# A change to a kernel

A Trainium2 kernel in raw Bass. Each change is traced through the code before it is run; then its result is given, and at the end why.

## The inputs

The reference program's inputs, by name, type and shape:

~~~text
L0_attn_x: float32 [16, 512, 128]
L0_attn_Wq: float32 [128, 128]
L0_attn_Wk: float32 [128, 128]
L0_attn_Wv: float32 [128, 128]
L0_ffn_gate_w: float32 [128, 8]
L0_ffn_gate_b: float32 [8]
L0_ffn_w1: float32 [8, 128, 512]
L0_ffn_b1: float32 [8, 512]
L0_ffn_w2: float32 [8, 512, 128]
L0_ffn_b2: float32 [8, 128]
L1_attn_W_qkv: float32 [384, 128]
L1_ffn_router_W: float32 [128, 8]
L1_ffn_router_b: float32 [8]
L1_ffn_W1: float32 [8, 128, 512]
L1_ffn_b1: float32 [8, 512]
L1_ffn_W2: float32 [8, 512, 128]
L1_ffn_b2: float32 [8, 128]
~~~

## The kernel

This version passes the check below. Parts that the changes do not touch are left out, as marked.

~~~python
from contextlib import ExitStack
import concourse.bass as bass
from concourse import mybir
P = 128
ALU = mybir.AluOpType
ACT = mybir.ActivationFunctionType
AX = mybir.AxisListType
F32 = mybir.dt.float32
F16 = mybir.dt.float16
I32 = mybir.dt.int32
U32 = mybir.dt.uint32
RSQRT_SEED = 0x5F3759DF
NEWTON = 3
def past(engine, sem, value):
    if not (isinstance(value, int) and value <= 0):
        engine.wait_ge(sem, value)
def in_pairs(engine, n, body, peeled=1):
    for b in range(2 * peeled):
        body(b, b // 2, b % 2)
    with engine.Fori(peeled, n // 2 - 1) as j:
# ... lines 21 to 24 left out
def within(b, n):
    return not isinstance(b, int) or 0 <= b < n
def build(nc, x_d, wq_d, wk_d, wv_d, gate_w, gate_b, ew1, eb1, ew2, eb2, wqkv_d, router_w, router_b,
          fw1, fb1, fw2, fb2, out_d):
    NB, TB, D = x_d.shape
    E, _, FF = ew1.shape
    NH = 16
    DH = D // NH
    K = TB // P
    NT = NB * K
    NU = NB // 2
    NJ = NU // 2
    KU = 2 * K
    KH = K // 2
    C = FF // P
# ... lines 40 to 46 stand in the diff
    MTP = MT + 1
    LN_EPS, L2_EPS, K_EPS = 1e-5, 1e-12, 1e-6
    QK_SCALE = float(D) ** -0.5
    KV_SCALE = float(DH) ** -0.5
# ... lines 51 to 63 stand in the diff
        w2_16 = sb("w2_16", [P, E, 2, C, D], F16)
        b1_rows = sb("b1_rows", [2 * E * C, P], F32)
        b1 = sb("b1", [P, 2, E, C], F32)
        b2_rows = sb("b2_rows", [2 * E, D], F32)
        b2_16 = sb("b2_16", [2 * E, 2, D], F16)
        b2 = sb("b2", [2, 2, E, D], F16)
        w_in = sb("w_in", [P, 2, 2, FF], F32)
# ... lines 71 to 78 left out
        xg = sb("xg", [P, RING, 2, RW], F32)
        wsmall = xg[:, :, :, :].rearrange("p s t n -> p (s t n)")[:, 0:6 * D].rearrange(
            "p (i n) -> p i n", i=6)
        m16 = sb("m16", [P, 2, D], F16)
        wv16 = sb("wv16", [P, 2, D], F16)
        wqkv16 = sb("wqkv16", [P, 2, 3 * D], F16)
# ... lines 85 to 91 stand in the diff
        nw_y = sb("nw_y", [P, 2 * KU], F32)
        nw_a = sb("nw_a", [P, 2 * KU], F32)
        shift = sb("shift", [P, 2 * KU], F32)
        lg = sb("lg", [P, NT, E], F32)
        best = sb("best", [P, NT], F32)
        expert = sb("expert", [P, NT], F32)
        second = sb("second", [P, NT // 2], F32)
        gate = sb("gate", [P, NT], F32)
        onehot = sb("onehot", [P, NT, E], F16)
        small = sb("small", [P, 8, E], F32)
        smalli = sb("smalli", [P, 2, E], I32)
        tile_expert = sb("tile_expert", [P, MTP], I32)
        pos = sb("pos", [P, NT], U32)
        token = sb("token", [P, NT], U32)
        tv = sb("tv", [P, 4 * 2 * TB // 2], F32)
        t16 = tv[:, 0:2 * TB].bitcast(F16).rearrange("p (b h n) -> p b h n", b=2, h=2)
        xnf = tv[:, :].rearrange("p (b k d) -> p b k d", b=2, k=KU)
        v16 = tv[:, 2 * TB:4 * TB].bitcast(F16).rearrange("p (b h k n) -> p b h k n", b=2, h=2, k=K)
        prob = sb("prob", [P, 2, TB], F32)
        pt16 = sb("pt16", [P, 2, 2, K, P], F16)
        nmax = sb("nmax", [P, K], F32)
        rsum = sb("rsum", [P, K], F32)
# ... lines 114 to 120 stand in the diff
        ks = sb("ks", [P, 1], F32)
        ss = sb("ss", [P, 2, 3, KH * 2 * NH], F32)
        half30 = sb("half30", [P, 1], F32)
        rdn = sb("rdn", [P, K, NH], F32)
        xgt = sb("xgt", [P, 2, 2, TS], F16)
        h32 = pt16[:, :, :, :, :].rearrange("p a b k n -> p (a b k n)").bitcast(F32).rearrange(
# ... lines 127 to 140 stand in the diff
        s_small = sem("s_small")
        s_b2 = sem("s_b2")
        s_x = [sem(f"s_x{p}") for p in range(2)]
# ... lines 144 to 157 stand in the diff
                ["under_top", "gate_e", "gate"]]
        L = [{n: sem(f"{n}_{l}") for n in NAMES + ONLY[l]} for l in range(2)]
        LIN = {n: sem(f"lin_{n}") for n in ["qkv", "sq_v", "step", "rstep", "rdn", "r0", "qn", "exp", "sp", "kv", "qt", "kvs",
                                            "qts", "out", "att"]}
        def xnt(b):
# ... lines 163 to 177 stand in the diff
            src = t[bass.ds(2 * u, 2)] if not isinstance(u, int) else t[2 * u:2 * u + 2]
            return src.rearrange("o (k p) d -> p (o k) d", p=P)
        def weights_high(engine, copy, l, e, j, p):
            def of(t):
                return t[:, bass.ds(e, 1)] if not isinstance(e, int) else t[:, e:e + 1]
            S = L[l]
            engine.wait_ge(S[f"w1_in{p}"], 16 * (j + 1))
            copy(of(w1_16)[:, :, 0, :], w_in[:, p, 0:1, :]).then_inc(S["w1_hi"], 1)
            engine.wait_ge(S[f"w2_in{p}"], 16 * (j + 1))
            copy(of(w2_16).rearrange("p o h c d -> p o h (c d)")[:, :, 0, :], w_in[:, p, 1:2, :]).then_inc(S["w2_hi"], 1)
        def experts_of(engine, first, n):
            src = (tile_expert[0:1, first:first + n] if isinstance(first, int)
                   else tile_expert[0:1, bass.ds(first, n)])
            _, values = nc.values_load_multi_w_load_instructions(
                src, engines=[engine.engine], min_val=0, max_val=E - 1,
                skip_runtime_bounds_check_because="the routing clamps them to the number of experts")
            return [bass.ds(value, 1) for value in values]
        block = ctx.enter_context(nc.Block())
        @block.sync
# ... lines 197 to 203 stand in the diff
                S = L[l]
                past(sp_, S["w1_lo"], e - 1)
                sp_.dma_start(w_in[:, p, 0, :], of(w1).rearrange("o d f -> d (o f)")).then_inc(S[f"w1_in{p}"], 16)
# ... lines 207 to 218 stand in the diff
                sp_.dma_start(wsmall[:, i, :], w).then_inc(s_small, 16)
            sp_.dma_start(wsmall[:, 3:6, :], wqkv_d.rearrange("(g o) d -> o g d", g=3)).then_inc(s_small, 16)
            for l, (w, b) in enumerate(((gate_w, gate_b), (router_w, router_b))):
                sp_.dma_start(rw32[:, l, :], w).then_inc(s_small, 16)
                sp_.dma_start(rbias[:, l, :], b.rearrange("(o e) -> o e", o=1).to_broadcast([P, E])).then_inc(s_small, 16)
            for l, b in enumerate((eb1, fb1)):
                sp_.dma_start(b1_rows[l * E * C:(l + 1) * E * C, :], b.rearrange("e (c p) -> (e c) p", p=P)).then_inc(
                    s_small, 16)
            for l, b in enumerate((eb2, fb2)):
                sp_.dma_start(b2_rows[l * E:l * E + E, :], b).then_inc(s_b2, 16)
            weights = (ew1, ew2)
            for u in range(2):
# ... lines 231 to 248 stand in the diff
            sp_.dma_start(b2[:, :, :, :], b2_d).then_inc(s_b2_in, 16)
            def experts(l):
                def rows(t, s):
                    part = t[bass.ds(s * TS, TS)] if not isinstance(s, int) else t[s * TS:s * TS + TS]
                    return part.rearrange("(t p) n -> p t n", p=P)
                def step(s, j, r):
                    past(sp_, L[l][f"st{r}"], 32 * j)
                    src = rows_d[l][bass.ds(s * TS, TS)] if not isinstance(s, int) else rows_d[l][s * TS:s * TS + TS]
                    sp_.dma_start(xg[:, r, :, :], src.rearrange("(t p) n -> p t n", p=P)).then_inc(
                        L[l][f"ld{r}"], 16)
                for i in range(8):
                    sp_.wait_ge(L[l][f"scat{i}"], 16 * NT // 8)
                for s in range(RING):
                    step(s, 0, s)
                with sp_.Fori(1, MT // RING) as j:
                    for r in range(RING):
                        step(RING * j + r, j, r)
                for s in range(MT // RING * RING, MT):
                    step(s, s // RING, s % RING)
                for r in range(RING):
                    sp_.wait_ge(L[l][f"st{r}"], 32 * len(range(r, MT, RING)))
            experts(0)
            weights = (fw1, fw2)
            for j in range(2):
                for p in range(2):
                    load_x(1, 2 * j + p, j, p)
            for e in range(2):
                load_expert(1, e, 0, e, *weights)
            with sp_.Fori(1, NJ - 1) as j:
                for p in range(2):
                    load_x(1, 2 * j + 2 + p, j + 1, p)
                for p in range(2):
                    load_expert(1, 2 * j + p, j, p, *weights)
            for p in range(2):
                load_expert(1, E - 2 + p, NJ - 1, p, *weights)
            experts(1)
# ... lines 285 to 299 stand in the diff
                   allow_small_or_imprecise_dtypes=True).then_inc(s_const, 1)
            g.iota(token[:].bitcast(I32), [[P, NT]], base=0, channel_multiplier=1).then_inc(s_const, 1)
            pool.wait_ge(s_const, 11)
            g.affine_select(out=ident32[:], in_=ident32[:], compare_op=ALU.not_equal, fill=1.0, base=0,
                            pattern=[[-1, P]], channel_multiplier=1).then_inc(s_const, 1)
            g.affine_select(out=before16[:], in_=ones16[:], compare_op=ALU.is_gt, fill=0.0, base=0,
                            pattern=[[1, P]], channel_multiplier=-1).then_inc(s_const, 1)
            hm = headmask[:, :].rearrange("p (h d) -> p h d", h=NH)
            g.affine_select(out=hm, in_=hm, compare_op=ALU.is_ge, fill=0.0, base=0,
                            pattern=[[-DH, NH], [0, DH]], channel_multiplier=1).then_inc(s_const, 1)
            g.affine_select(out=headcol[:], in_=headcol[:], compare_op=ALU.is_ge, fill=0.0, base=0,
                            pattern=[[-DH, NH]], channel_multiplier=1).then_inc(s_const, 1)
            pool.wait_ge(s_const, 15)
            g.affine_select(out=hm, in_=hm, compare_op=ALU.is_ge, fill=0.0, base=DH - 1,
                            pattern=[[DH, NH], [0, DH]], channel_multiplier=-1).then_inc(s_const, 1)
# ... lines 315 to 321 stand in the diff
                S = L[l]
                w1o = of(w1_16)
                w2o = of(w2_16).rearrange("p o h c d -> p o h (c d)")
                pool.wait_ge(S["w1_hi"], e + 1)
                g.tensor_tensor(w1o[:, :, 1, :], w_in[:, p, 0:1, :], w1o[:, :, 0, :], ALU.subtract).then_inc(
                    S["w1_lo"], 1)
                pool.wait_ge(S["w2_hi"], e + 1)
                g.tensor_tensor(w2o[:, :, 1, :], w_in[:, p, 1:2, :], w2o[:, :, 0, :], ALU.subtract).then_inc(
                    S["w2_lo"], 1)
            def norm_stage(l):
                S = L[l]
                def body(j):
                    if within(j - 1, NJ):
                        weights_low(l, 2 * j - 1, 1)
                    for p in range(2):
# ... lines 337 to 339 left out
                        g.tensor_tensor(hl[:, :, 1, :], xnf[:, p, :, :], hl[:, :, 0, :], ALU.subtract).then_inc(
                            S["lo"], 1)
                    weights_low(l, 2 * j, 0)
                for j in range(NJ):
                    body(j)
# ... lines 345 to 351 stand in the diff
                if l == 1:
                    pool.wait_ge(L[1]["gate"], 1)
                for t in range(NT):
                    if l == 0:
                        pool.wait_ge(L[0]["att"], t + 1)
                    else:
                        pool.wait_ge(LIN["att"], t // K + 1)
                    past(pool, L[l][f"scat{t % 8}"], 16 * (t // 8))
                    g.indirect_dma_start(rows_d[l][:, :], bass.IndirectOffsetOnAxis(pos[:, t:t + 1], 0),
# ... lines 361 to 375 stand in the diff
                experts(l)
        @block.scalar
        def _(act):
            a = nc.scalar
            def norm_stage(l):
                S = L[l]
# ... lines 382 to 388 stand in the diff
                                     bias=shift[:, n:n + 1]).then_inc(S["xn"], 1)
                def to_sbuf(u, p):
                    act.wait_ge(S["xt"], u + 1)
                    for i, b in enumerate((2 * u, 2 * u + 1)):
# ... lines 393 to 395 left out
                def body(j):
# ... lines 397 to 399 left out
                    if within(j - 1, NJ):
                        for p in range(2):
                            to_sbuf(2 * j - 2 + p, p)
                    if l == 1 and j < NJ - 1:
# ... lines 404 to 407 left out
                for j in range(NJ):
# ... lines 409 to 411 left out
                if l == 1:
                    experts_high(NJ - 1)
# ... lines 414 to 417 left out
            def attention():
# ... lines 419 to 431 left out
                def result(b, u, q):
                    act.wait_ge(S["rcp"], u + 1)
                    act.wait_ge(S["pv"], u + 1)
                    a.activation(att(b)[:, q, :], bank[:, 6, 0:D], ACT.Copy,
                                 scale=rden[:, q:q + 1]).then_inc(S["att"], 1)
# ... lines 437 to 439 left out
                def body(b, j, p):
                    for q in range(K):
                        u = K * b + q
                        if within(u - 2, NT):
                            result(b if q >= 2 else b - 1, u - 2, (q + 2) % K)
                        if within(u + 1, NT):
                            softmax_exp(u + 1, (q + 1) % K)
                        if q == 0 and within(b + 1, NB):
# ... lines 448 to 453 left out
                        if q == 2 and within(b + 1, NB):
                            v_high(b + 1, 1 - p)
                in_pairs(act, NB, body)
                result(NB - 1, NT - 2, 2)
                result(NB - 1, NT - 1, 3)
            def linear_attention():
# ... lines 460 to 469 left out
                def inv_norm(b, i):
# ... lines 471 to 473 left out
                    a.activation(r, ss[:, i, 0, :], ACT.Ln, scale=2.0 ** 30).then_inc(S["r0"], 1)
                    act.wait_ge(S["r0"], 3 * h + 1)
                    a.activation(r, r, ACT.Exp, scale=-0.5, bias=half30[:, 0:1]).then_inc(S["r0"], 1)
                    act.wait_ge(S["r0"], 3 * h + 2)
                    a.activation(ss[:, i, 2, :], r, ACT.Square).then_inc(S["r0"], 1)
                def softplus(b, i, p):
# ... lines 480 to 484 left out
                    a.activation(sp[:, p, KH * i:KH * i + KH, :], x, ACT.Ln, bias=1.0).then_inc(S["sp"], 1)
# ... lines 486 to 489 left out
                def body(b, j, p):
                    for i in range(2):
                        if within(b, NB):
                            inv_norm(b, i)
                        if i == 0 and within(b, NB):
                            front(b, 1, p)
                        if i == 1 and within(b + 1, NB):
                            front(b + 1, 0, 1 - p)
                        if i == 0 and within(b - 1, NB):
                            softplus(b - 1, 1, 1 - p)
                        if i == 1 and within(b, NB):
                            softplus(b, 0, p)
                        if i == 1 and within(b - 1, NB):
                            q_out(b - 1)
                front(0, 0, 0)
                in_pairs(act, NB, body)
                body(NB, 0, 0)
            def experts(l):
                S = L[l]
                def hidden(u, r, e):
                    for g in range(2):
                        act.wait_ge(S["up"], 2 * u + g + 1)
                        past(act, S["h_lo"], 2 * u - 1 + g)
                        for c in range(2):
                            n = 2 * g + c
                            a.activation(h32[:, g, c * TS:c * TS + TS],
                                         bank[:, 2 + 2 * (r % 2) + g, c * TS:c * TS + TS],
                                         ACT.Gelu if l == 0 else ACT.Relu,
                                         bias=b1[:, l, e, n:n + 1].rearrange("p o c -> p (o c)")).then_inc(S["h"], 1)
                        if g in HIGH_ON_ACT[l]:
                            past(act, S["down"], u - 1)
                            act.wait_ge(S["h"], 4 * u + 2 * g + 2)
                            a.activation(h16[:, r % 2, 0, 2 * g:2 * g + 2, :].rearrange("p c n -> p (c n)"),
                                         h32[:, g, :], ACT.Copy).then_inc(S["h_hi"], 1)
                def of_sum(u, r):
                    act.wait_ge(S["down"], u + 1)
                    past(act, S["y_v"], u - 1)
                    y = bank[:, 6 + r % 2, 0:2 * D].rearrange("p (t d) -> p t d", t=2)
                    if l == 0:
                        a.activation(act_y[:, r % 2, :, :], y, ACT.Tanh).then_inc(S["act_y"], 1)
# ... lines 530 to 536 stand in the diff
                e = experts_of(act, 0, TURN)
                for u in range(TURN):
                    hidden(u, u, e[u])
                    if u:
                        of_sum(u - 1, u - 1)
                with act.Fori(1, MT // TURN) as j:
# ... lines 543 to 559 left out
        def _(dve):
            v = nc.vector
            count = [0]
            def link(ins):
                count[0] += 1
                ins.then_inc(s_step, 1)
# ... lines 566 to 569 left out
            def small_weights():
# ... lines 571 to 575 left out
                link(v.tensor_scalar(wsmall[:, 0, :], bank[:, 4, 0:D], QK_SCALE, None, ALU.mult))
# ... lines 577 to 584 left out
                dve.wait_ge(s_prep_mm, 4)
                v.tensor_copy(b1[:, :, :, :].rearrange("p l e c -> p (l e c)"), bank[:, 7, 0:2 * E * C]).then_inc(s_prep, 1)
            def norm_stage(l):
                S = L[l]
                def statistics(j):
# ... lines 590 to 596 stand in the diff
                    dve.wait_ge(S["rstd"], NJ)
# ... lines 598 to 604 stand in the diff
                    if u < NU - 1:
                        dve.wait_ge(S["xn"], KU * (u + 1))
                    v.tensor_copy(unit_hl(u)[:, :, 0, :], xnf[:, p, :, :]).then_inc(S["hi"], 1)
                def body(j):
                    n = [0]
                    def step(ins, wait=True):
                        n[0] += 1
                        ins.then_inc(S["norm_step"], 1)
                        if wait:
                            dve.wait_ge(S["norm_step"], NORM_STEPS * j + n[0])
                    dve.wait_ge(S["stats"], 2 * KU * (j + 1))
                    for p in range(2):
                        for k in range(KU):
                            step(v.bn_aggr(mv[:, p, k, :], stats[:, p, k, :]), wait=p and k == KU - 1)
                    m = mv[:, :, :, :].rearrange("p a k t -> p (a k) t")
                    vv, y, w = nw_v[:], nw_y[:], nw_a[:]
                    past(dve, S["xn"], 2 * KU * j)
                    step(v.tensor_scalar(vv, m[:, :, 1], LN_EPS, None, ALU.add))
                    step(v.tensor_scalar(y.bitcast(I32), vv.bitcast(I32), -0.5, float(RSQRT_SEED), ALU.mult, ALU.add))
                    for _ in range(NEWTON):
                        step(v.tensor_tensor(w, y, y, ALU.mult))
                        step(v.scalar_tensor_tensor(out=w, in0=w, scalar=-0.5, in1=vv, op0=ALU.mult, op1=ALU.mult))
                        step(v.scalar_tensor_tensor(out=y, in0=w, scalar=1.5, in1=y, op0=ALU.add, op1=ALU.mult))
                    v.scalar_tensor_tensor(out=shift[:], in0=m[:, :, 0], scalar=-1.0, in1=y,
                                           op0=ALU.mult, op1=ALU.mult).then_inc(S["rstd"], 1)
# ... lines 630 to 632 left out
                    if within(j - 2, NJ):
                        for p in range(2):
                            keep_logits(2 * j - 4 + p, p)
                    if within(j + 1, NJ):
                        statistics(j + 1)
                    if j == NJ - 1:
# ... lines 639 to 645 left out
                def keep_logits(u, p):
                    dve.wait_ge(S["logits"], u + 1)
                    v.tensor_tensor(unit(lg, u), bank[:, 4 + p, 0:KU * E].rearrange("p (k e) -> p k e", k=KU),
                                    rbias[:, l, :].unsqueeze(1).to_broadcast([P, KU, E]), ALU.add).then_inc(S["lg"], 1)
                statistics(0)
                for j in range(NJ):
                    body(j)
                choose(l, 0)
                for u in range(NU - 4, NU):
# ... lines 655 to 660 stand in the diff
                values, one = lg[:, of, :], onehot[:, of, :]
                top_value, chosen = best[:, of], expert[:, of]
                mask = scratch[l][:, 0:NT // 2 * E].rearrange("p (t e) -> p t e", e=E)
                from_last_of_all = from_last[:].unsqueeze(1).to_broadcast(wide)
                def spread(t):
                    return t.unsqueeze(2).to_broadcast(wide)
                def top(out):
                    link(v.tensor_reduce(top_value, values, AX.X, ALU.max))
                    link(v.tensor_tensor(mask, values, spread(top_value), ALU.is_equal))
                    link(v.tensor_tensor(mask, mask, from_last_of_all, ALU.mult))
                    link(v.tensor_reduce(out, mask, AX.X, ALU.max))
                top(chosen)
                if l == 0:
                    link(v.tensor_tensor(mask, from_last_of_all, spread(chosen), ALU.is_equal))
                    link(v.scalar_tensor_tensor(out=values, in0=mask, scalar=-3.0e38, in1=values, op0=ALU.mult,
                                                op1=ALU.add))
# ... lines 677 to 681 left out
            def routing(l):
                S = L[l]
                tot, incl, rank = (scratch[l][:, n * NT * E:(n + 1) * NT * E] for n in range(3))
                cmp = scratch[l][:, 3 * NT * E:3 * NT * E + MTP * E].rearrange("p (t e) -> p t e", e=E)
# ... lines 686 to 692 left out
                def expert_starts():
                    dve.wait_ge(S["routed"], 2)
                    link(v.tensor_tensor_scan(incl, tot, tot, 0.0, ALU.add, ALU.max))
                    ends = inc_v[:, :, NT - 1]
# ... lines 697 to 699 left out
                    link(v.tensor_scalar(smalli[:, 0, :], n, float(TS - 1), None, ALU.add))
                    link(v.tensor_scalar(smalli[:, 1, :], smalli[:, 0, :], TS.bit_length() - 1, None,
                                         ALU.arith_shift_right))
                def expert_tiles():
                    link(v.tensor_copy(nt, smalli[:, 1, :]))
                    link(v.tensor_tensor_scan(tc, nt, nt, 0.0, ALU.add, ALU.max))
                    link(v.tensor_tensor(delta, tc, nt, ALU.subtract))
                    link(v.scalar_tensor_tensor(out=delta, in0=delta, scalar=float(TS), in1=start, op0=ALU.mult,
                                                op1=ALU.subtract))
                    link(v.tensor_tensor(incl, incl, tot, ALU.subtract))
                def token_slots():
                    link(v.tensor_tensor(inc_v, inc_v, delta.unsqueeze(2).to_broadcast([P, E, NT]), ALU.add))
                    te = incl.rearrange("p (e t) -> p t e", e=E)
                    tt = tot.rearrange("p (t e) -> p t e", e=E)
                    link(v.tensor_tensor(tt, te, rank.rearrange("p (t e) -> p t e", e=E), ALU.add))
                    link(v.tensor_tensor(tt, tt, onehot[:], ALU.mult))
                    with nc.allow_low_precision(reason="whole numbers below 2^24, summed in float32"):
                        v.tensor_reduce(pos[:], tt, AX.X, ALU.add).then_inc(S["routed"], 1)
                def tile_experts():
                    link(v.tensor_tensor(cmp, tile_no[:].unsqueeze(2).to_broadcast([P, MTP, E]),
                                         tc.unsqueeze(1).to_broadcast([P, MTP, E]), ALU.is_ge))
                    link(v.tensor_reduce(rank[:, 0:MTP], cmp, AX.X, ALU.add))
                    v.tensor_scalar(tile_expert[:], rank[:, 0:MTP], float(E - 1), None, ALU.min).then_inc(
                        S["routed"], 1)
# ... lines 724 to 730 stand in the diff
                def t_low(b, p):
                    dve.wait_ge(S["t_hi"], b + 1)
                    v.tensor_tensor(t16[:, p, 1, :], bank[:, 7, :], t16[:, p, 0, :], ALU.subtract).then_inc(S["t_lo"], 1)
                def v_low(b, p):
# ... lines 735 to 737 left out
                def row_max(u, q):
                    dve.wait_ge(S["score"], u + 1)
                    past(dve, S["expd"], u - 3)
                    v.tensor_reduce(nmax[:, q:q + 1], bank[:, q, :], AX.X, ALU.max, negate=True).then_inc(S["rmax"], 1)
# ... lines 742 to 748 left out
                def body(b, j, p):
                    for q in range(K):
                        u = K * b + q
                        if within(u + 2, NT):
                            row_max(u + 2, (q + 2) % K)
                        if q == 0 and within(b + 1, NB):
# ... lines 755 to 757 left out
                        v.reciprocal(rden[:, q:q + 1], rsum[:, q:q + 1]).then_inc(S["rcp"], 1)
# ... lines 759 to 762 left out
                        if q == 2 and within(b + 1, NB):
                            v_low(b + 1, 1 - p)
                        if isinstance(b, int) and b == 0:
                            stages[q]()
                in_pairs(dve, NB, body)
            def linear_attention():
                S = LIN
                st = S["step"]
                def front(b, i):
# ... lines 772 to 774 left out
                    v.tensor_reduce(norm2.rearrange("p (k h) -> p k h", k=KH),
                                    sq[:, i, :, :].rearrange("p k (h d) -> p k h d", d=DH), AX.X, ALU.add
                                    ).then_inc(st, 1)
                    dve.wait_ge(st, 4 * h + 1)
                    v.tensor_scalar(norm2, norm2, L2_EPS * L2_EPS, None, ALU.max).then_inc(st, 1)
                def normalise(b, i, p):
# ... lines 781 to 783 left out
                    v.scalar_tensor_tensor(out=w, in0=w, scalar=-0.5, in1=norm2, op0=ALU.mult,
                                           op1=ALU.mult).then_inc(st, 1)
                    dve.wait_ge(st, 4 * h + 3)
                    v.scalar_tensor_tensor(out=r, in0=w, scalar=1.5, in1=r, op0=ALU.add, op1=ALU.mult).then_inc(st, 1)
                    dve.wait_ge(st, 4 * h + 4)
                    dve.wait_ge(S["sq_v"], 2 * h + 2)
                    both = slice(KH * i, KH * i + KH)
                    v.tensor_tensor(qk_n[:, p, both, :].rearrange("p k (h d) -> p k h d", d=DH),
                                    bank[:, both, 0:2 * D].rearrange("p k (h d) -> p k h d", d=DH),
                                    r.rearrange("p (k h) -> p k h", k=KH).unsqueeze(3).to_broadcast(
                                        [P, KH, 2 * NH, DH]), ALU.mult).then_inc(S["qn"], 1)
                def state(b):
                    dve.wait_ge(S["kv"], b + 1)
                    rs = S["rstep"]
                    v.tensor_scalar(ks[:], bank[:, 4, D:D + 1], K_EPS, None, ALU.add).then_inc(rs, 1)
                    v.tensor_tensor(kvs[:, 0:D], bank[:, 4, 0:D], headmask[:], ALU.mult).then_inc(rs, 1)
                    dve.wait_ge(rs, 2 * b + 2)
                    v.tensor_scalar(kvs[:, D:D + NH], headcol[:], ks[:, 0:1], None, ALU.mult).then_inc(S["kvs"], 1)
                def result(b):
# ... lines 803 to 805 left out
                    v.reciprocal(rdn[:, :, :].rearrange("p (a k) h -> p a k h", a=2), o[:, :, :, D:D + NH]).then_inc(rd, 1)
                    dve.wait_ge(rd, b + 1)
                    dst = att(b)
                    for i in range(2):
                        both = slice(2 * i, 2 * i + 2)
                        ins = v.tensor_tensor(dst[:, both, :].rearrange("p k (h d) -> p k h d", d=DH),
                                              o[:, i, :, 0:D].rearrange("p k (h d) -> p k h d", d=DH),
                                              rdn[:, both, :].unsqueeze(3).to_broadcast([P, 2, NH, DH]), ALU.mult)
                    ins.then_inc(S["att"], 1)
                def body(b, j, p):
                    for i in range(2):
                        if within(b - 2, NB):
                            (state, result)[i](b - 2)
                        if within(b, NB):
                            normalise(b, i, p)
                        if i == 0 and within(b, NB):
                            front(b, 1)
                        if i == 1 and within(b + 1, NB):
                            front(b + 1, 0)
                        if isinstance(b, int) and b == 0:
# ... lines 826 to 831 left out
                in_pairs(dve, NB, body)
                body(NB, 0, 0)
                body(NB + 1, 0, 1)
            def experts(l):
                S = L[l]
                def turned(s, r):
                    dve.wait_ge(S["xg_t"], s + 1)
                    past(dve, S["up"], 2 * s - 2)
                    v.tensor_copy(xgt[:, r % 2, :, :],
                                  bank[:, r % 2, 0:TS].bitcast(F16).rearrange("p (h n) -> p h n", h=2)
                                  ).then_inc(S["xg_s"], 1)
                def hidden(u, r):
                    past(dve, S["down"], u - 1)
                    for g in range(2):
                        hi, lo = (h16[:, r % 2, n, 2 * g:2 * g + 2, :].rearrange("p c n -> p (c n)") for n in range(2))
                        if g in HIGH_ON_ACT[l]:
                            dve.wait_ge(S["h_hi"], len(HIGH_ON_ACT[l]) * u + g + 1)
                        else:
                            dve.wait_ge(S["h"], 4 * u + 2 * g + 2)
                            v.tensor_copy(hi, h32[:, g, :]).then_inc(S["h_hi_v"], 1)
# ... lines 852 to 870 stand in the diff
                    if within(s - 1, MT):
# ... lines 872 to 880 stand in the diff
                    for r in range(TURN):
                        step(TURN * j + r, j, r)
                last = MT // TURN * TURN
                for s in range(last, MT + 2):
# ... lines 885 to 892 left out
        def _(pe):
# ... lines 894 to 899 left out
            pe.wait_ge(s_const, 18)
# ... lines 901 to 904 left out
            pe.transpose(bank[:, 7, 0:2 * E * C], b1_rows[:], ident32[0:2 * E * C, 0:2 * E * C]).then_inc(s_prep_mm, 1)
            def norm_stage(l):
# ... lines 907 to 927 left out
                def body(j):
                    if within(j - 1, NJ):
# ... lines 930 to 935 left out
                for j in range(NJ):
# ... lines 937 to 944 left out
            def attention():
# ... lines 946 to 984 left out
                def body(b, j, p):
                    for q in range(K):
                        u = K * b + q
                        if q == 0 and within(b + 1, NB):
                            t_of(b + 1)
                        if within(u + 2, NT):
# ... lines 991 to 995 left out
                        if q == 2 and within(b + 1, NB):
                            v_of(b + 1)
                        if within(u - 1, NT):
                            weigh(u - 1, (q + 3) % K, p if q else 1 - p)
                in_pairs(pe, NB, body)
                weigh(NT - 1, K - 1, 1)
            def linear_attention():
# ... lines 1003 to 1010 left out
                def state(b, p):
                    pe.wait_ge(S["sp"], 2 * b + 2)
                    past(pe, S["kvs"], b)
                    for k in range(K):
                        m = pe.matmul(bank[:, 4, 0:D + 2], sp[:, p, k, D:2 * D], v_one[:, p, k, :],
# ... lines 1016 to 1018 left out
                    for k in range(K):
                        m = pe.transpose(bank[:, 5, k * P:k * P + P], sp[:, p, k, 0:D], ident32[:])
# ... lines 1021 to 1030 left out
                def body(b, j, p):
                    for i in range(2):
                        if i == 0 and within(b, NB):
                            qkv(b, 1)
                        if i == 1 and within(b + 1, NB):
                            qkv(b + 1, 0)
                        if i == 0 and within(b - 2, NB):
                            read(b - 2)
                        if i == 1 and within(b - 1, NB):
# ... lines 1040 to 1043 left out
                in_pairs(pe, NB, body, peeled=2)
                body(NB, 0, 0)
                body(NB + 1, 0, 1)
            def experts(l):
                S = L[l]
                def turn(s, j, r):
                    pe.wait_ge(S[f"ld{r % RING}"], 16 * (2 * j + r // RING + 1))
                    past(pe, S["xg_s"], s - 1)
                    dst = bank[:, r % 2, 0:TS].bitcast(F16).rearrange("p (h t n) -> p h t n", h=2, t=2)
                    for h in range(2):
                        for t in range(2):
                            m = pe.transpose(dst[:, h, t, :], xg[:, r % RING, t, 0:D].bitcast(F16)[:, h * D:h * D + D], ident16[:])
                    m.then_inc(S["xg_t"], 1)
                def up(s, r, e):
                    pe.wait_ge(S["xg_s"], s + 1)
                    for g in range(2):
                        past(pe, S["h_lo"], 2 * s - 3 + g)
                        for c in range(2 * g, 2 * g + 2):
                            out = bank[:, 2 + 2 * (r % 2) + g, c % 2 * TS:c % 2 * TS + TS]
                            m = product(out, lambda h: w1_16[:, e, h, c * P:c * P + P], lambda h: xgt[:, r % 2, h, :])
                        m.then_inc(S["up"], 1)
                def down(s, r, e):
                    pe.wait_ge(S["h_lo"], 2 * s + 2)
                    past(pe, S["y_v"], s - 1)
                    for t in range(2):
                        out = bank[:, 6 + r % 2, t * D:t * D + D]
                        pe.matmul(out, ones16[0:2, :], b2[:, l, e, :].rearrange("h o d -> h (o d)"), start=True, stop=False)
                        for c in range(C):
                            m = product(out, lambda h: h16[:, r % 2, h, c, t * P:t * P + P],
                                        lambda h: w2_16[:, e, h, c, :], start=False, stop=c == C - 1)
                    m.then_inc(S["down"], 1)
# ... lines 1075 to 1083 left out
                for part in ("w1_lo", "w2_lo"):
                    pe.wait_ge(S[part], E)
# ... lines 1086 to 1121 left out
~~~

## The check

Each version is built for the chip and then run in the instruction-level simulator with its race detector on. The run must end, and the outputs must be finite and agree with the reference within bounds. A version can fail by a data race, a semaphore race, a deadlock, NaN or inf, wrong values, a read of memory that it has not written, or a refusal by the build. The simulator fills memory that was never written with NaN and refuses most reads of bytes that still belong to an earlier tile.

## Change 1, to the kernel above

~~~diff
--- before.py
+++ after.py
@@ -40,7 +40,8 @@
     TS = 2 * P
     MT = NT * P // TS + E - 1
     SLOTS = MT * TS
-    RW = 2 * D + 2
+    ID, GATE, X, ATT = D, D + 1, D + 2, 2 * D + 2
+    RW = 3 * D + 2
     ROW = 2 * RW
     RING = 6
     TURN = 2 * RING
@@ -51,13 +52,12 @@
     assert D == P and K == 4 and NB % 4 == 0 and C == 4 and NU == E
     rows_d = [nc.dram_tensor(f"sorted_rows_{l}", (SLOTS, RW), F32, kind="Internal").ap() for l in range(2)]
     b2_d = nc.dram_tensor("b2_halves", (2, 2, E, D), F16, kind="Internal").ap()
-    sums_d = out_d.rearrange("b t d -> (b t) d")
+    tokens_d = out_d.rearrange("b t d -> (b t) d")
     with ExitStack() as ctx:
         def sb(name, shape, dt):
             return ctx.enter_context(nc.sbuf_tensor(name, shape, dt))
         def sem(name):
             return ctx.enter_context(nc.semaphore(name))
-        x_sb = sb("x_sb", [P, NT, D], F32)
         rows = sb("rows", [P, NT, RW], F32)
         xnt_last = sb("xnt_last", [P, K, D], F32)
         w1_16 = sb("w1_16", [P, E, 2, FF], F16)
@@ -85,7 +85,6 @@
         rw32 = sb("rw32", [P, 2, E], F32)
         rw16 = sb("rw16", [P, 2, 2, E], F16)
         rbias = sb("rbias", [P, 2, E], F32)
-        work = sb("work", [P, 2, KU * D], F32)
         stats = sb("stats", [P, 2, KU, 6], F32)
         mv = sb("mv", [P, 2, KU, 2], F32)
         nw_v = sb("nw_v", [P, 2 * KU], F32)
@@ -114,7 +113,6 @@
         rden = sb("rden", [P, K], F32)
         qk_n = tv[:, :].rearrange("p (b k n) -> p b k n", b=2, k=K)
         sq = prob[:, :, :].rearrange("p a (k n) -> p a k n", k=KH)
-        sp = work[:, :, :].rearrange("p b (k n) -> p b k n", k=K)
         v_one = sb("v_one", [P, 2, K, D + 2], F32)
         q_t = pt16[:, 0, :, :, :].rearrange("p b k n -> p (b k n)").bitcast(F32)
         kvs = sb("kvs", [P, D + NH], F32)
@@ -127,14 +125,14 @@
             "p (a n) -> p a n", a=2)
         h16 = sb("h16", [P, 2, 2, C, TS], F16)
         y_sb = prob[:, :, :].rearrange("p a n -> p (a n)").rearrange("p (s t d) -> p s t d", t=2, d=D)
+        sp = h16[:, :, :, :, :].rearrange("p a b c n -> p (a b c n)").bitcast(F32).rearrange(
+            "p (b k n) -> p b k n", b=2, k=K)
         act_y = tv[:, 0:2 * TS].rearrange("p (s t d) -> p s t d", s=2, t=2)
-        scratch = [work[:, :, :].rearrange("p a n -> p (a n)"),
-                   h16[:, :, :, :, :].rearrange("p a b c n -> p (a b c n)").bitcast(F32)]
-        PER = SLOTS // P
-        REPEAT = min(n for n in range(1, PER + 1) if PER % n == 0 and PER // n * RW <= 2 * C * TS)
-        pad_rows = h16[:, :, :, :, :].rearrange("p a b c n -> p (a b c n)").bitcast(I32)[
-            :, 0:PER // REPEAT * RW].rearrange("p (r n) -> p r n", n=RW)
-        HIGH_ON_ACT = ((0, 1), (0,))
+        scratch = [h16[:, :, :, :, :].rearrange("p a b c n -> p (a b c n)").bitcast(F32),
+                   w_in[:, :, :, :].rearrange("p a b n -> p (a b n)")]
+        pad_row = sb("pad_row", [P, RW], I32)
+        PARTS = 6
+        HIGH_ON_ACT = ((0,), (0,))
         bank = ctx.enter_context(nc.psum_tensor("bank", [P, 8, 512], F32))
         s_const = sem("s_const")
         s_zeroed = [sem(f"s_zeroed{l}") for l in range(2)]
@@ -144,14 +142,13 @@
         s_prep = sem("s_prep")
         s_prep_mm = sem("s_prep_mm")
         s_step = sem("s_step")
-        s_sums = sem("s_sums")
         s_b2_16 = sem("s_b2_16")
         s_b2_in = sem("s_b2_in")
         NORM_STEPS = 2 * KU + 2 + 3 * NEWTON
         NAMES = ["w1_in0", "w2_in0", "w1_in1", "w2_in1", "w1_hi", "w2_hi", "w1_lo", "w2_lo",
                  "stats", "norm_step", "rstd", "xn", "hi", "lo", "xt", "xts", "logits", "lg", "onehot", "routed", "rank",
                  "scat0", "scat1", "scat2", "scat3", "scat4", "scat5", "scat6", "scat7",
-                 "xg_t", "xg_s", "up", "h", "h_hi", "h_hi_v", "h_lo", "down", "act_y", "y_att", "y_v"
+                 "xg_t", "xg_s", "up", "h", "h_hi", "h_hi_v", "h_lo", "down", "act_y", "silu", "y_att", "y_v"
                  ] + [f"ld{r}" for r in range(RING)] + [f"st{r}" for r in range(RING)]
         ONLY = [["t_mm", "t_hi", "t_lo", "v_mm", "v_hi", "v_lo", "score", "rmax", "expd", "rcp", "pt", "pt_hi",
                  "pt_lo", "pv", "att"],
@@ -163,15 +160,17 @@
             if isinstance(b, int) and b == NB - 1:
                 v = xnt_last[:, :, :]
             else:
-                v = rows[:, K * b + K:K * b + 2 * K, D:2 * D] if isinstance(b, int) else \
-                    rows[:, bass.ds(K * b + K, K), D:2 * D]
+                v = rows[:, K * b + K:K * b + 2 * K, ATT:RW] if isinstance(b, int) else \
+                    rows[:, bass.ds(K * b + K, K), ATT:RW]
             return v.bitcast(F16).rearrange("p k (h n) -> p h k n", h=2)
         def att(b):
-            return tiles(rows, b)[:, :, D:2 * D]
+            return tiles(rows, b)[:, :, ATT:RW]
         def tiles(t, b):
             return t[:, bass.ds(K * b, K)] if not isinstance(b, int) else t[:, K * b:K * b + K]
         def unit(t, u):
             return t[:, bass.ds(KU * u, KU)] if not isinstance(u, int) else t[:, KU * u:KU * u + KU]
+        def unit_x(u):
+            return unit(rows, u)[:, :, X:X + D]
         def unit_hl(u):
             return unit(rows, u)[:, :, 0:D].bitcast(F16).rearrange("p k (h d) -> p k h d", h=2)
         def unit_rows(t, u):
@@ -197,7 +196,7 @@
         def _(sp_):
             def load_x(l, u, j, p):
                 past(sp_, s_x[p], 16 * (NJ * l + j))
-                sp_.dma_start(unit(x_sb, u), unit_rows(out_d if l else x_d, u)).then_inc(s_x[p], 16)
+                sp_.dma_start(unit_x(u), unit_rows(out_d if l else x_d, u)).then_inc(s_x[p], 16)
             def load_expert(l, e, j, p, w1, w2):
                 def of(t):
                     return t[bass.ds(e, 1)] if not isinstance(e, int) else t[e:e + 1]
@@ -207,12 +206,10 @@
                 past(sp_, S["w2_lo"], e - 1)
                 sp_.dma_start(w_in[:, p, 1, :].rearrange("p (c d) -> p c d", c=C),
                               of(w2).rearrange("o (c p) d -> p (o c) d", p=P)).then_inc(S[f"w2_in{p}"], 16)
-            def fill_rows(l):
-                n = PER // REPEAT * RW
-                sp_.dma_start(rows_d[l].bitcast(I32).rearrange("(p a r) d -> p a (r d)", p=P, a=1).rearrange(
-                    "p a (c n) -> p (a c) n", n=n),
-                    pad_rows.rearrange("p (o r) n -> p o (r n)", o=1).to_broadcast([P, REPEAT, n])
-                    ).then_inc(s_zeroed[l], 16)
+            def fill_rows(l, part):
+                n = SLOTS // P // PARTS
+                sp_.dma_start(rows_d[l].bitcast(I32).rearrange("(p r) d -> p r d", p=P)[:, part * n:part * n + n, :],
+                              pad_row[:, :].unsqueeze(1).to_broadcast([P, n, RW])).then_inc(s_zeroed[l], 16)
             for u in range(2):
                 load_x(0, u, 0, u)
             for i, w in enumerate((wq_d, wk_d, wv_d)):
@@ -231,18 +228,16 @@
                 load_x(0, 2 + u, 1, u)
             for e in range(2):
                 load_expert(0, e, 0, e, *weights)
-            with sp_.Fori(1, NJ - 1) as j:
+            for j in range(2, NJ):
                 for p in range(2):
-                    load_x(0, 2 * j + 2 + p, j + 1, p)
+                    load_x(0, 2 * j + p, j, p)
+            sp_.wait_ge(s_const, 2)
+            for j in range(1, NJ):
                 for p in range(2):
+                    fill_rows(0, 2 * j - 2 + p)
                     load_expert(0, 2 * j + p, j, p, *weights)
-            for p in range(2):
-                load_expert(0, E - 2 + p, NJ - 1, p, *weights)
-            sp_.wait_ge(s_const, 2)
-            fill_rows(0)
-            fill_rows(1)
-            sp_.dma_start(out_d.rearrange("b (h t) d -> (b h) (t d)", h=P // NB),
-                          x_d.rearrange("b (h t) d -> (b h) (t d)", h=P // NB)).then_inc(s_sums, 16)
+            for part in range(PARTS):
+                fill_rows(1, part)
             sp_.wait_ge(s_b2_16, 1)
             sp_.dma_start(b2_d.rearrange("h l e d -> (l e) h d"), b2_16[:, :, :]).then_inc(s_b2_in, 16)
             sp_.wait_ge(s_b2_in, 16)
@@ -285,15 +280,15 @@
         @block.gpsimd
         def _(pool):
             g = nc.gpsimd
-            g.memset(pad_rows, 0).then_inc(s_const, 1)
+            g.memset(pad_row[:], 0).then_inc(s_const, 1)
             pool.wait_ge(s_const, 1)
-            g.memset(pad_rows[:, :, 2 * D:2 * D + 1], NT * P).then_inc(s_const, 1)
+            g.memset(pad_row[:, ID:ID + 1], NT * P).then_inc(s_const, 1)
             g.memset(ones16[:], 1.0).then_inc(s_const, 1)
             g.memset(ident32[:], 0.0).then_inc(s_const, 1)
             g.memset(headmask[:], KV_SCALE).then_inc(s_const, 1)
             g.memset(headcol[:], 1.0).then_inc(s_const, 1)
             g.memset(v_one[:], 1.0).then_inc(s_const, 1)
-            g.memset(rows[:, :, 2 * D + 1:RW], 0.0).then_inc(s_const, 1)
+            g.memset(rows[:, :, GATE:GATE + 1], 0.0).then_inc(s_const, 1)
             g.iota(from_last[:], [[-1, E]], base=E, channel_multiplier=0,
                    allow_small_or_imprecise_dtypes=True).then_inc(s_const, 1)
             g.iota(tile_no[:], [[1, MTP]], base=0, channel_multiplier=0,
@@ -315,7 +310,7 @@
             g.affine_select(out=headcol[:], in_=headcol[:], compare_op=ALU.is_ge, fill=0.0, base=DH - 1,
                             pattern=[[DH, NH]], channel_multiplier=-1).then_inc(s_const, 1)
             g.tensor_copy(ident16[:], ident32[:]).then_inc(s_const, 1)
-            g.tensor_copy(rows[:, :, 2 * D:2 * D + 1].bitcast(U32), token[:].unsqueeze(2)).then_inc(s_const, 1)
+            g.tensor_copy(rows[:, :, ID:ID + 1].bitcast(U32), token[:].unsqueeze(2)).then_inc(s_const, 1)
             def weights_low(l, e, p):
                 def of(t):
                     return t[:, bass.ds(e, 1)] if not isinstance(e, int) else t[:, e:e + 1]
@@ -345,7 +340,7 @@
                 weights_low(l, E - 1, 1)
             def scatter(l):
                 pool.wait_ge(L[l]["routed"], 3)
-                pool.wait_ge(s_zeroed[l], 16)
+                pool.wait_ge(s_zeroed[l], 16 * PARTS)
                 pool.wait_ge(s_const, 19)
                 pool.wait_ge(L[l]["hi"], NU)
                 pool.wait_ge(L[l]["lo"], NU)
@@ -361,15 +356,12 @@
                                          rows[:, t, :], None).then_inc(L[l][f"scat{t % 8}"], 16)
             def experts(l):
                 S = L[l]
-                if l == 0:
-                    pool.wait_ge(s_sums, 16)
                 for s in range(MT):
                     pool.wait_ge(S["y_v"], s + 1)
                     for t in range(2):
-                        to = xg[:, s % RING, t, 2 * D:2 * D + 1].bitcast(U32)
-                        g.indirect_dma_start(sums_d, bass.IndirectOffsetOnAxis(to, 0), y_sb[:, s % 4, t, :], None,
-                                             bounds_check=NT * P - 1, oob_is_err=False, compute_op=ALU.add
-                                             ).then_inc(S[f"st{s % RING}"], 16)
+                        to = xg[:, s % RING, t, ID:ID + 1].bitcast(U32)
+                        g.indirect_dma_start(tokens_d, bass.IndirectOffsetOnAxis(to, 0), y_sb[:, s % 4, t, :], None,
+                                             bounds_check=NT * P - 1, oob_is_err=False).then_inc(S[f"st{s % RING}"], 16)
             for l in range(2):
                 norm_stage(l)
                 scatter(l)
@@ -382,7 +374,7 @@
                 def normalised(u, j, p):
                     act.wait_ge(S["rstd"], j + 1)
                     past(act, S["lo"], u - 1)
-                    x = unit(x_sb, u)
+                    x = unit_x(u)
                     for k in range(KU):
                         n = p * KU + k
                         a.activation(xnf[:, p, k, :], x[:, k, :], ACT.Identity, scale=nw_y[:, n:n + 1],
@@ -530,7 +522,7 @@
                     else:
                         for t in range(2):
                             a.activation(act_y[:, r % 2, t, :], y[:, t, :], ACT.Silu,
-                                         scale=xg[:, r % RING, t, 2 * D + 1:RW]).then_inc(S["act_y"], 1)
+                                         scale=xg[:, r % RING, t, GATE:GATE + 1]).then_inc(S["act_y"], 1)
                 nc.scalar.preload_act_table_set("gelu_and_others" if l == 0 else "silu_and_others")
                 act.wait_ge(s_prep, 7)
                 act.wait_ge(S["routed"], 4)
@@ -590,7 +582,7 @@
                     for p in range(2):
                         u = 2 * j + p
                         dve.wait_ge(s_x[p], 16 * (NJ * l + j + 1))
-                        x = unit(x_sb, u)
+                        x = unit_x(u)
                         for k in range(KU):
                             v.bn_stats(stats[:, p, k, :], x[:, k, :]).then_inc(S["stats"], 1)
                 def normalised(u):
@@ -598,7 +590,7 @@
                     dve.wait_ge(S["lo"], u - 1)
                     for k in range(KU):
                         n = KU + k
-                        ins = v.tensor_scalar(xnf[:, 1, k, :], unit(x_sb, u)[:, k, :], nw_y[:, n:n + 1],
+                        ins = v.tensor_scalar(xnf[:, 1, k, :], unit_x(u)[:, k, :], nw_y[:, n:n + 1],
                                               shift[:, n:n + 1], ALU.mult, ALU.add)
                     link(ins)
                 def high(u, p):
@@ -655,6 +647,8 @@
                     keep_logits(u, u % 2)
             def choose(l, half):
                 S = L[l]
+                if l == 1:
+                    dve.wait_ge(S["w2_lo"], E)
                 dve.wait_ge(S["lg"], NU // 2 * (half + 1))
                 of = slice(half * NT // 2, (half + 1) * NT // 2)
                 wide = [P, NT // 2, E]
@@ -724,7 +718,7 @@
                     if l == 1:
                         dve.wait_ge(S["gate_e"], 1)
                         link(v.tensor_reduce(gate[:], lg[:], AX.X, ALU.add))
-                        v.reciprocal(rows[:, :, 2 * D + 1], gate[:]).then_inc(S["gate"], 1)
+                        v.reciprocal(rows[:, :, GATE], gate[:]).then_inc(S["gate"], 1)
                 return counts, expert_starts, expert_tiles, token_slots, tile_experts
             def attention():
                 S = L[0]
@@ -852,19 +846,18 @@
                             dve.wait_ge(S["h_hi_v"], u + 1)
                         v.tensor_tensor(lo, h32[:, g, :], hi, ALU.subtract).then_inc(S["h_lo"], 1)
                 def of_sum(u, j, r):
-                    out, rows_att = y_sb[:, r % 4, :, :], xg[:, r % RING, :, D:2 * D]
+                    out, rows_x, rows_att = y_sb[:, r % 4, :, :], xg[:, r % RING, :, X:X + D], xg[:, r % RING, :, ATT:RW]
                     free = S[f"st{(r - 4) % RING}"]
                     past(dve, free, 32 * (2 * j + (r - 4) // RING + 1))
+                    dve.wait_ge(S["act_y"], (l + 1) * (u + 1))
                     if l == 0:
-                        dve.wait_ge(S["act_y"], u + 1)
-                        v.tensor_tensor(out, bank[:, 6 + r % 2, 0:2 * D].rearrange("p (t d) -> p t d", t=2), rows_att,
-                                        ALU.mult).then_inc(S["y_att"], 1)
-                        dve.wait_ge(S["y_att"], u + 1)
-                        v.scalar_tensor_tensor(out=out, in0=act_y[:, r % 2, :, :], scalar=1.0, in1=out, op0=ALU.add,
-                                               op1=ALU.mult).then_inc(S["y_v"], 1)
-                    else:
-                        dve.wait_ge(S["act_y"], 2 * u + 2)
-                        v.tensor_tensor(out, act_y[:, r % 2, :, :], rows_att, ALU.mult).then_inc(S["y_v"], 1)
+                        v.scalar_tensor_tensor(out=out, in0=act_y[:, r % 2, :, :], scalar=1.0,
+                                               in1=bank[:, 6 + r % 2, 0:2 * D].rearrange("p (t d) -> p t d", t=2),
+                                               op0=ALU.add, op1=ALU.mult).then_inc(S["silu"], 1)
+                        dve.wait_ge(S["silu"], u + 1)
+                    v.tensor_tensor(out, act_y[:, r % 2, :, :] if l else out, rows_att, ALU.mult).then_inc(S["y_att"], 1)
+                    dve.wait_ge(S["y_att"], u + 1)
+                    v.tensor_tensor(out, out, rows_x, ALU.add).then_inc(S["y_v"], 1)
                 def step(s, j, r):
                     if within(s, MT):
                         turned(s, r)
@@ -872,9 +865,6 @@
                         hidden(s - 1, r - 1)
                     if within(s - 2, MT):
                         of_sum(s - 2, j, r - 2)
-                if l == 0:
-                    for zeroed in s_zeroed:
-                        dve.wait_ge(zeroed, 16)
                 for s in range(TURN):
                     step(s, 0, s)
                 with dve.Fori(1, MT // TURN) as j:
~~~

### Trace

1. The diff, in order.
 - Row layout: ID=D, GATE=D+1, X=D+2, ATT=2D+2, RW=3D+2 (386).
 - `sums_d` becomes `tokens_d`. `x_sb` and `work` go.
 - `sp` moves to `h16`. `scratch[0]` moves to `h16` and `scratch[1]` to `w_in`.
 - `pad_row` [P,386] replaces `pad_rows`. PARTS=6. `HIGH_ON_ACT` for layer 0 becomes (0,).
 - Semaphore `s_sums` goes and `silu` comes.
 - `xnt`/`att` use ATT:RW, and `unit_x` is a slice of `rows`.
 - `load_x` targets `rows`. `fill_rows` is split into parts. The layer-0 load loop of sync is unrolled and the x-to-out copy goes.
 - Pool: memsets and the id column move, the zeroed wait becomes 96, and the output scatter loses its add.
 - ACT and DVE read `unit_x`; ACT reads the GATE column and DVE writes it.
 - `choose(1, …)` waits `w2_lo` E.
 - `of_sum` gets three stages. The DVE waits on `s_zeroed` go.

2. Sizes. K=4 gives TB=512, C=4 gives FF=512, and NU=E. The sync loop fills parts 0..2(NJ-1)-1. Six parts need NJ=4, so NB=16, E=8, NT=64. MT=32+7=39, SLOTS=9984, 9984/128=78 rows per partition, and 78/6=13. The constants agree, and every row of `rows_d` gets a filler.

3. Space in bytes per partition. `rows` goes 64·258·4=66048 to 98816 (+32768). `x_sb` is -32768. `xg` goes 12·258·4=12384 to 18528 (+6144). `work` is -8192. `pad_row` is +1544. The net is -504. Adding up the printed tensors with about 2048 for the left-out constants gives roughly 211520, under about 208 KiB. The change shrinks the total, so space closes.

4. Views. `h16` holds 2·2·4·256=4096 halves, that is 2048 floats. `sp` needs 2·4·256=2048. `scratch` needs 3·512+40·8=1856, and `w_in` has 2048 floats. `wsmall` needs 768 of slot 0's 772 floats. All fit.

5. Does a layer-0 `load_x` into `rows` collide with pool's memset of GATE or the id copy? Columns 130..257 against 129 and 128: disjoint. Does the scatter read X before it lands? `scatter` waits `hi` NU, DVE increments `hi` after statistics, and those waited on `s_x`. For layer 1, sync issues `load_x(1, …)` after `experts(0)`, which waited all eight `scat` semaphores to 128 and all `st`. So the old rows are read and `out_d` is complete.

6. Fillers. j=1: parts 0,1. j=2: parts 2,3. j=3: parts 4,5. Experts loaded are 0,1 and then 2..7, the same set as before. `sp_.wait_ge(s_const, 2)` needs only pool's two `pad_row` memsets, the first instructions there, so nothing waits in a circle. Six DMAs share `s_zeroed[l]`, and the only wait is for the full 96. The Trainium skill's DMA page warns about intermediate counts of a shared semaphore; none is waited for.

7. The removed DVE wait on `s_zeroed` kept `h16` unwritten while filler DMAs read it. `pad_row` is now its own tensor and is never rewritten, so the need is gone.

8. `scratch[0]` in `h16`: DVE writes it in `choose(0, …)` and routing. Could ACT's `h16` write in `experts(0)` come early? It waits `h`, which follows `up`, then `xg_s`, which DVE issues after its whole attention. Ordered.

9. `sp` in `h16`. Before: PE's `down(38)` of layer 0 reads `h16`, and ACT's `of_sum` waits `down` 39 before ACT goes on to layer 1. After: ACT's first `h16` write in `experts(1)` waits `up`, which PE issues after its `state` matmuls. The TensorE page says matmuls complete in program order. Both ends hold.

10. `scratch[1]` in `w_in`: `w2_lo` 8 means pool subtracted expert 7. Pool's `w1_lo` instructions are earlier on its queue, and pool waited `w1_hi`/`w2_hi`, so high copies and loads are over. No later load writes `w_in`.

11. Can that wait deadlock? It sits in `choose(1,0)`, before `keep_logits(4..7)`. Pool's `weights_low(1,7,1)` needs `hi` for units 6 and 7. The printed DVE tail after the bodies has only `choose` and `keep_logits`, so `high` falls inside the bodies. It also needs ACT's `experts_high(3)`, behind ACT's last `to_sbuf`, hence `xt` 8 from PE. By then DVE has kept logits 0..3. If two banks are reused (4+p), logits 4 and 5 need `lg` 3 and 4, which are available. Only logits 6 and 7 would need `keep_logits(4)` and `(5)`. A cycle would need PE's transpose of unit 7 behind the logits of unit 6. The PE lines are left out, so this order is not shown; no printed line forms the cycle.

12. `HIGH_ON_ACT` for layer 0. Trip u=0: ACT writes hi for g=0, `h_hi`=1, and DVE waits 1·0+0+1=1. For g=1 DVE waits `h` 4, copies, increments `h_hi_v` to 1 and waits 1. Trip u=38: waits are `h_hi` 39, `h` 156, `h_hi_v` 39. ACT overwrites h32 g=1 only at `h_lo` 2u. The counts match.

13. `of_sum`, layer 0: waits `act_y` u+1, then out=(tanh+1)·y with one PSUM input, then `silu` u+1, times att, `y_att` u+1, plus x, `y_v`. Layer 1: `act_y` 2(u+1) matches two increments per unit. The products equal the old ones, reordered. PE's `down` waits `y_v` s-1, so bank 6+r%2 is read before reuse. Slot r%4 of `y_sb` still waits on `st{(r-4)%6}`.

14. `xg` slot reuse: sync waits `st{r}` 32·j. Those scatters follow `y_v`, which now follows the X read as well as the ATT read. Ordered.

15. Output without the add: each token owns one slot, and filler ids are 8192 against `bounds_check` 8191, so they are skipped. Each row of `out_d` is written once per layer with x included. Is `out_d` read unwritten by layer 1? All 8192 ids appear once, so no. Layer-1 writes follow `y_v`, behind DVE's `s_x` waits, so they follow the reads of `out_d`. Filler rows carry zero in X, ATT and GATE, so they stay finite. Unordered scatters touch distinct rows, the same form as the `rows_d` scatters.

16. Semaphores: 53 names twice, plus about 45, against the 256 on the core, of which some are reserved. `s_const` still totals 19, since its increments are unchanged in number.

17. Weighing: no fault follows from the printed lines. The riskiest new access is `scratch[1]` over `w_in`, closed by `dve.wait_ge(S["w2_lo"], E)`. The remaining doubt is whether that wait closes a circle through the unseen PE order. The forecast is a pass.

Verdict before the run: it passes the check (chance of passing: 83 in 100).

### Result

The version passed the check. It also gave the right result on a Trainium2 chip.

## Why change 1 passed

A near version produced NaN or inf:

~~~text
NonfiniteError: sorted_rows_0 has 31354 nan elements, 31.729679404145077%
~~~

From that version to this one (the hunks that bear on the fault; 4 others are left out):

~~~diff
--- before.py
+++ after.py
@@ -131,5 +131,6 @@
         scratch = [h16[:, :, :, :, :].rearrange("p a b c n -> p (a b c n)").bitcast(F32),
                    w_in[:, :, :, :].rearrange("p a b n -> p (a b n)")]
-        pad_row = sb("pad_row", [P, GATE], I32)
+        pad_row = sb("pad_row", [P, RW], I32)
+        PARTS = 6
         HIGH_ON_ACT = ((0,), (0,))
         bank = ctx.enter_context(nc.psum_tensor("bank", [P, 8, 512], F32))
@@ -206,7 +207,8 @@
                 sp_.dma_start(w_in[:, p, 1, :].rearrange("p (c d) -> p c d", c=C),
                               of(w2).rearrange("o (c p) d -> p (o c) d", p=P)).then_inc(S[f"w2_in{p}"], 16)
-            def fill_rows(l):
-                sp_.dma_start(rows_d[l].bitcast(I32).rearrange("(p r) d -> p r d", p=P)[:, :, 0:GATE],
-                              pad_row[:, :].unsqueeze(1).to_broadcast([P, SLOTS // P, GATE])).then_inc(s_zeroed[l], 16)
+            def fill_rows(l, part):
+                n = SLOTS // P // PARTS
+                sp_.dma_start(rows_d[l].bitcast(I32).rearrange("(p r) d -> p r d", p=P)[:, part * n:part * n + n, :],
+                              pad_row[:, :].unsqueeze(1).to_broadcast([P, n, RW])).then_inc(s_zeroed[l], 16)
             for u in range(2):
                 load_x(0, u, 0, u)
~~~

The easiest place to break is the filler part of the sorted rows. Experts' tiles are padded to TS=256 slots, and `sp_.dma_start(xg[:, r, :, :], …)` loads all RW=386 columns of each slot, fillers included. So every column of a filler slot must be written in DRAM first. The passing version does it: `pad_row = sb("pad_row", [P, RW], I32)` is zeroed, `fill_rows` copies whole rows, six parts of 13 cover the 78 rows per partition, and `pool.wait_ge(s_zeroed[l], 16 * PARTS)` holds the scatter until all have landed.

The near version filled only `[:, :, 0:GATE]`, 129 columns. GATE, X and ATT, 257 columns, stayed unwritten in filler slots. Its message fits that exactly: 31354 = 122 × 257, and 31354 at 31.7297% gives 98816 = 256 × 386 elements, one tile load with 122 filler slots. The load itself read the NaN; the bounds check that drops filler ids acts only at the output scatter.

The old kernel's `fill_rows` also wrote full rows, from `pad_rows` of width RW. The rule comes from the check's statement on unwritten memory and from the message.

The trace in hindsight. The forecast was right. Step 15 decided the filler case, "Filler rows carry zero in X, ATT and GATE", resting on step 2's 78/6=13 and step 6's list of parts 0 to 5. Recounted: the net space change is -504 bytes, the view sizes 2048, 1856 and 772 hold, the `h` wait at u=38 is 156, and 53 names are correct. 

Step 3's total of "roughly 211520" and its 2048 bytes of constants rest partly on left-out lines; the build accepting the kernel settles that it fits. Step 11 rested on left-out PE and DVE lines; the pass settles its open doubt, since no cycle formed through `dve.wait_ge(S["w2_lo"], E)`.

To carry over. When a change widens a DRAM row that is filled, scattered and loaded back whole, check that the filler write covers every column the load reads, in every slot, even slots whose results are later dropped by a bounds check.
